# A change to a kernel

A Trainium2 kernel in raw Bass for eight cores. Each change is traced through the code before it is run; then its result is given, and at the end why.

## The inputs

From the reference program:

~~~python
kernel_name = 'mk_perceiver_d1_seqx_r2_bfb7d6'
~~~

The reference program's inputs, by name, type and shape, before any split over the cores:

~~~text
x: float32 [16, 64, 512]
ctx_768: float32 [16, 512, 384]
L0_xattn_Wq: float32 [512, 512]
L0_xattn_bq: float32 [512]
L0_xattn_Wk: float32 [384, 512]
L0_xattn_bk: float32 [512]
L0_xattn_Wv: float32 [384, 512]
L0_xattn_bv: float32 [512]
L0_xattn_Wo: float32 [512, 512]
L0_xattn_bo: float32 [512]
L0_attn_w_qkv: float32 [512, 3072]
L0_attn_w_out: float32 [1024, 512]
L0_attn_b_out: float32 [512]
L0_attn_ln_gamma: float32 [512]
L0_attn_ln_beta: float32 [512]
L0_ffn_W_fc: float32 [2048, 512]
L0_ffn_b_fc: float32 [2048]
L0_ffn_A_fc: float32 [16, 512]
L0_ffn_B_fc: float32 [2048, 16]
L0_ffn_W_proj: float32 [512, 2048]
L0_ffn_b_proj: float32 [512]
L0_ffn_A_proj: float32 [16, 2048]
L0_ffn_B_proj: float32 [512, 16]
~~~

## The kernel

This version passes the check below. Parts that the changes do not touch are left out, as marked.

~~~python
from contextlib import ExitStack
import numpy as np
import concourse.bass as bass
from concourse import mybir
from concourse.alu_op_type import AluOpType as ALU
ACT = mybir.ActivationFunctionType
F32 = mybir.dt.float32
F32R = mybir.dt.float32r
I32 = mybir.dt.int32
X, XY = mybir.AxisListType.X, mybir.AxisListType.XY
MAX = bass.bass_isa.ReduceOp.max
CORES = 8
P = 128
DMA = 16
BANK = 512
SBUF_FROM, SBUF_TO = 16512, 229144
B, Q, S, D, C = 2, 64, 512, 512, 384
TOK = B * Q
DC, CC, SC = D // P, C // P, S // P
HEADS, LHEADS, DH = 16, 32, 32
PAIRS = HEADS // 2
INNER = LHEADS * DH
G = INNER // P
F = 2048
FT = F // P
R = 16
LR = 32
SCALE = DH ** -0.5
CLAMP = 10000.0
REST = 1792
RESTS = 14
RING = 6
BY_VECTOR = (0, 6, 10)
VW = DH + 1
BY_SCALAR = 10
NANS = B * PAIRS + RESTS - len(BY_VECTOR)
QMAX = 127.0
MAGIC = 1.5 * 2.0 ** 23
LORA = 2.0
NORM_EPS = (1e-5, 1e-5, 1e-6, 1e-5)
PIECES = (4, 5, 0, 1, 2, 3)
class Arena:
    def __init__(self, nc, at, to):
        self.nc, self.at, self.to = nc, at, to
    def place(self, name, shape, dtype=F32):
        size = 4 * int(np.prod(shape[1:]))
        t = self.nc.alloc_sbuf_tensor_at(name, shape, dtype, offset=self.at)
        self.last = self.at
        self.at += -(-size // 32) * 32
        assert self.at <= self.to, (name, self.at, self.to)
        return t
    def over(self, name, shape, dtype):
        return self.nc.alloc_sbuf_tensor_at(name, shape, dtype, offset=self.last)
def perceiver(nc, a, out):
    with ExitStack() as st:
        def sem(name):
            return st.enter_context(nc.semaphore(name))
        pairs = [st.enter_context(nc.psum_tensor(f"banks{i}", [P, 2, BANK], F32)) for i in range(4)]
        keep = Arena(nc, SBUF_FROM, SBUF_TO)
        place = keep.place
        resid = place("resid", [P, D])
        ident = place("ident", [P, P])
        ones = place("ones", [P, P])
        xn = place("xn", [P, D])
        outs = keep.over("outs", [P, B, D // 2], F32)
        xnT = place("xnT", [P, DC, TOK])
        bo_rows = place("bo_rows", [P, D])
        col_biases = place("col_biases", [P, 3, DC])
        bq, bk, bv = (col_biases[:, i, :] for i in range(3))
# ... lines 70 to 76 left out
        bounds = [place(f"bounds{i}", [P, 1]) for i in range(2)]
        rawmax = [place(f"rawmax{i}", [P, 1]) for i in range(2)]
        negmax = [place(f"negmax{i}", [P, 1]) for i in range(2)]
        rsum = place("rsum", [P, 4])
        rowmax = [place(f"rowmax{i}", [P, 2, 4]) for i in range(2)]
        rowsum = [place(f"rowsum{i}", [P, 4, 2]) for i in range(2)]
        absmax = place("absmax", [P, 2, 4])
# ... lines 84 to 88 left out
        wq, wo, wqkv = place("wq", [P, DC, D]), place("wo", [P, DC, D]), place("wqkv", [P, 6, DC, BANK])
# ... lines 90 to 123 left out
        work_to = SBUF_TO
        cross = Arena(nc, work_at, work_to)
        keys[0] = cross.place("keys0", [P, PAIRS, S], F32R)
        vals = [cross.place(f"vals{b}", [P, SC, HEADS, VW]) for b in range(B)]
        qT = cross.place("qT", [P, DC, TOK])
        at = cross.over("at", [P, DC, B, Q], F32)
        q_high, q_low = (cross.place(n, [P, PAIRS, B, 2 * Q], F32R) for n in ("q_high", "q_low"))
        probs = [cross.place(f"probs{i}", [P, S]) for i in range(2)]
        probsT = [cross.place(f"probsT{i}", [P, S]) for i in range(2)]
        wv_raw = cross.place("wv_raw", [P, CC, D])
        latent = Arena(nc, work_at, work_to)
        wout = latent.place("wout", [P, G, D])
# ... lines 136 to 142 left out
        U, S_ps, T_ps, O_ps = ([pair[:, i, :] for i in range(2)] for pair in pairs)
# ... lines 144 to 153 left out
        ident_ready, ones_set, consts_set = sem("ident_ready"), sem("ones_set"), sem("consts_set")
# ... lines 155 to 157 left out
        q_ready, bq_scaled, q_biased, q_is_high, q_spread = sem("q_ready"), sem("bq_scaled"), sem("q_biased"), sem("q_is_high"), sem("q_spread")
        unit_ready, k_high, k_low, v_ready = sem("unit_ready"), sem("k_high"), sem("k_low"), sem("v_ready")
        scores_ready, rawmax_ready, max_ready, exp_done, clamped = (sem(n) for n in ("scores_ready", "rawmax_ready", "max_ready", "exp_done", "clamped"))
        turned, pv_ready, sum_inverted, out_taken = (sem(n) for n in ("turned", "pv_ready", "sum_inverted", "out_taken"))
        copied_by_dve, copied_by_act = sem("copied_by_dve"), sem("copied_by_act")
        nan_step, nan_summed = sem("nan_step"), sem("nan_summed")
        uniform_summed, uniform_copied, uniform_turned, uniform_ready, outs_turned, at_biased, at_ready = (sem(n) for n in ("uniform_summed", "uniform_copied", "uniform_turned", "uniform_ready", "outs_turned", "at_biased", "at_ready"))
        y_ready, x_biased, x_ready, beta_added = sem("y_ready"), sem("x_biased"), sem("x_ready"), sem("beta_added")
        piece_ready, piece_copied, lvals_zeroed, lvals_ready = sem("piece_ready"), sem("piece_copied"), sem("lvals_zeroed"), sem("lvals_ready")
        lscores_ready, lmax_ready, shifted, lexp_done = (sem(n) for n in ("lscores_ready", "lmax_ready", "shifted", "lexp_done"))
# ... lines 168 to 178 left out
        UNITS = [(kind, b, u) for b in range(B) for kind in ("keys", "values") for u in range(DC)]
        BESIDE = {0: [6], 1: [7], **{n: [n + 6] for n in range(2, 10)}}
        SEEN_BESIDE_BY_ACT = {1: (2,), 2: (3,), 3: (4,), 4: (5,), 6: (8,), 7: (9,), 8: (12,), 9: (13,)}
        SEEN_BESIDE_BY_DVE = {0: 0, 6: 6, 8: 10}
        WK_PARTS = slice(0, P), slice(P, 2 * P), slice(2 * P, D)
        def own(e):
            return slice(64 * e, 64 * e + 64)
        def unit_bank(w):
            return (U + S_ps)[w] if w < DC else U[w % 2]
        def used_up(w):
            kind, b, u = UNITS[w]
            return (k_low, 2 * (4 * b + u + 1)) if kind == "keys" else (v_ready, 4 * b + u + 1)
        def seen(i):
            pairs_before = sum(i >= v for v in BY_VECTOR)
            if any(i in (v, v + 1) for v in BY_VECTOR):
                return seen_by_dve, pairs_before
            return seen_by_act, i + 1 - 2 * pairs_before
        def turned_copied(n):
            return (copied_by_dve, n + 1) if n < BY_SCALAR else (copied_by_act, n + 1 - BY_SCALAR)
        def output_half(i):
            return slice((1 - i) * D // 2, (2 - i) * D // 2)
        def by_chunk(ap):
            return ap.rearrange("p (c n) -> p c n", c=4)
        def turned_norm(half):
            return norm_banks[half][:, 0:2 * P].rearrange("p (c n) -> p c n", c=2)
        def latent_values(k, b, e):
            to = lvals[b][64 * e:64 * e + 64, 8 * k:8 * k + 8, e, :]
            return to, S_ps[k][64 * b:64 * b + 64, :].rearrange("p (j e d) -> p j e d", j=8, e=2)[:, :, e, :]
        def octet(o):
            return lprobs[:, 4 * (o // 2):4 * (o // 2) + 4, 2 * (o % 2):2 * (o % 2) + 2, :]
        def queries(r):
            return qT[32 * r:32 * r + 32].rearrange("p c (b q) -> p c b q", b=B)
        def placed_queries(t, r, at_rows):
            by_half = t[32 * at_rows:32 * at_rows + 32].rearrange("p (c i) b n -> p c i b n", i=2)
            return by_half[:, :, r // 2, :, (r % 2) * Q:(r % 2 + 1) * Q]
        def high_queries(r, at_rows):
            return placed_queries(q_high, r, at_rows)
        def low_queries(r):
            return placed_queries(q_low, r, r)
        @block.sync
        def _(sp):
            sp.dma_start(wk_raw[:, :, WK_PARTS[0]], a["wk"][:, :, WK_PARTS[0]]).then_inc(wk_loaded[0], DMA)
            for c in range(CC):
                sp.dma_start(ctx_raw[0][:, c, :], a["ctx"][:, 0, c, :]).then_inc(ctx0_loaded[c], DMA)
            for i in (1, 2):
                sp.dma_start(wk_raw[:, :, WK_PARTS[i]], a["wk"][:, :, WK_PARTS[i]]).then_inc(wk_loaded[i], DMA)
            sp.dma_start(resid[:], a["x"]).then_inc(x_loaded, DMA)
            sp.dma_start(col_biases[:], a["col_biases"]).then_inc(cols_loaded, DMA)
            sp.dma_start(wv_raw[:], a["wv"]).then_inc(wv_loaded, DMA)
            sp.dma_start(wq[:], a["wq"]).then_inc(wq_loaded, DMA)
            sp.dma_start(ctx_raw[1][:], a["ctx"][:, 1]).then_inc(ctx1_loaded, DMA)
            for i in range(RESTS):
# ... lines 231 to 233 left out
                if i == 8:
                    sp.dma_start(wo[:], a["wo"]).then_inc(wo_loaded, DMA)
                    sp.dma_start(bo_rows[:], a["bo"].partition_broadcast(P)).then_inc(bo_loaded, DMA)
            for piece, last in zip(PIECES, (9, 9, 11, 12, 13, 13)):
# ... lines 238 to 241 left out
            sp.wait_ge(q_ready, 1)
            sp.dma_start(bout_row[:], a["b_out"].unsqueeze(0)).then_inc(rows_loaded, DMA)
            for n, t in (("gamma", gamma_rows), ("beta", beta_rows), ("b_proj", bproj_rows)):
                sp.dma_start(t[:], a[n].partition_broadcast(P)).then_inc(rows_loaded, DMA)
            sp.dma_start(aT_raw[:], a["aT"]).then_inc(lora_loaded, DMA)
            sp.wait_ge(unit_ready, len(UNITS))
            for i in range(4):
                sp.dma_start(wfc_raw[:, i, :], a["wfc"][:, i, :]).then_inc(wfc_loaded[i], DMA)
            sp.wait_ge(scores_ready, B * PAIRS)
            for i in range(4):
                sp.dma_start(wpj_raw[:, 4 * i:4 * i + 4, 0:D], a["wpj"][:, 4 * i:4 * i + 4, :]).then_inc(wpj_loaded[i], DMA)
# ... lines 253 to 262 left out
        def _(pool):
            pool.memset(ident[:], 0.0).then_inc(ident_ready, 1)
            pool.wait_ge(ident_ready, 1)
            pool.affine_select(out=ident[:], in_=ident[:], compare_op=ALU.not_equal, fill=1.0, base=0,
                               pattern=[[-1, P]], channel_multiplier=1).then_inc(ident_ready, 1)
            pool.memset(q_high[:].bitcast(F32), 0.0).then_inc(consts_set, 1)
            pool.memset(q_low[:].bitcast(F32), 0.0).then_inc(consts_set, 1)
            pool.memset(power[:], -0.5).then_inc(consts_set, 1)
            pool.memset(lowest[:], -CLAMP).then_inc(consts_set, 1)
            for b in range(B):
                pool.memset(vals[b][:, :, :, DH:VW], 1.0).then_inc(consts_set, 1)
            pool.wait_ge(consts_set, 6)
            def invert_deviation(k):
                pool.wait_ge(eps_added, k + 1)
                pool.tensor_tensor(rstd[:], variance[:], power[:], ALU.pow).then_inc(rstd_ready, 1)
            invert_deviation(0)
            pool.wait_ge(bo_loaded, DMA)
            pool.wait_ge(xn_ready, 2)
            pool.tensor_tensor(resid[:], resid[:], bo_rows[:], ALU.add).then_inc(x_biased, 1)
            invert_deviation(1)
            pool.wait_ge(pv_ready, B * PAIRS)
            for b in range(B):
                pool.memset(lvals[b][:], 0.0).then_inc(lvals_zeroed, 1)
            pool.wait_ge(xn_ready, 4)
            pool.wait_ge(rows_loaded, 4 * DMA)
            pool.tensor_tensor(resid[:], resid[:], beta_rows[:], ALU.add).then_inc(beta_added, 1)
            def whole_max(w):
                pool.wait_ge(wmax_ready, w + 1)
                pool.partition_all_reduce(allmax[:, w:w + 1], wmax[:, w:w + 1], P, MAX).then_inc(allmax_ready, 1)
            whole_max(0)
            whole_max(1)
            def low_rows(t, raw, k):
                rows, cols = slice(2 * LR, 3 * LR), slice(k * BANK, (k + 1) * BANK)
                pool.tensor_tensor(t[rows, cols], raw[rows, cols], t[rows, cols].bitcast(F32), ALU.subtract).then_inc(b_low, 1)
            pool.wait_ge(allmax_ready, 2)
            for k in range(F // BANK):
                pool.wait_ge(b_high, k // 2 + 1)
                low_rows(b_fc, bfc_raw, k)
            pool.wait_ge(b_low, F // BANK)
            invert_deviation(2)
            invert_deviation(3)
            pool.wait_ge(xn_ready, 6)
            pool.tensor_tensor(resid[:], resid[:], bproj_rows[:], ALU.add).then_inc(beta_added, 1)
            pool.wait_ge(beta_added, 2)
            pool.wait_ge(b_high, 3)
            low_rows(b_pj, bpj_raw, 0)
        @block.scalar
        def _(act):
            def see_rest(i):
                k = seen(i)[1]
                act.wait_ge(rest_loaded[(i + 2) % RING], (i // RING + 1) * DMA)
                act.activation(rest[(i + 2) % RING][:], rest[(i + 2) % RING][:], ACT.Copy, scale=0.0,
                               accum_out=nansum[:, B * PAIRS + k - 1:B * PAIRS + k]).then_inc(seen_by_act, 1)
            def unit(w):
                kind, b, u = UNITS[w]
                act.wait_ge(unit_ready, w + 1)
                if kind == "keys":
                    for e in range(2):
                        act.activation(keys[b][own(e), 2 * u + e, :], unit_bank(w)[own(e), :], ACT.Identity, bias=bk[own(e), u:u + 1]).then_inc(k_high, 1)
                else:
                    act.copy(vals[b][:, u, :, 0:DH], unit_bank(w)[:].rearrange("p (h d) -> p h d", h=HEADS)).then_inc(v_ready, 1)
            def take_norm(k):
                for half in range(2):
                    act.wait_ge(xn_turned, 2 * k + half + 1)
                    act.copy(xnT[:, 2 * half:2 * half + 2, :], turned_norm(half)).then_inc(xnT_ready, 1)
            def exponentials(n):
                act.wait_ge(max_ready, n + 1)
                if n >= 2:
                    act.wait_ge(turned, n - 1)
                act.activation(bounds[n % 2][:], lowest[:], ACT.Exp, bias=negmax[n % 2][:])
                act.activation(probs[n % 2][:], S_ps[n % 2][:], ACT.Exp, bias=negmax[n % 2][:],
                               accum_out=nansum[:, n:n + 1]).then_inc(exp_done, 1)
            def high_keys_weights(part):
                act.wait_ge(wk_loaded[part], DMA)
                act.copy(wkh[:, :, WK_PARTS[part]], wk_raw[:, :, WK_PARTS[part]]).then_inc(wk_high, 1)
            high_keys_weights(0)
            for c in range(CC):
# ... lines 340 to 348 left out
            act.wait_ge(wv_loaded, DMA)
            act.copy(wvh[:], wv_raw[:]).then_inc(wv_high, 1)
            act.wait_ge(q_ready, 1)
            act.wait_ge(bq_scaled, 1)
            for m in range(DC):
                act.activation(qT[:, m, :], T_ps[0][:, m * P:(m + 1) * P], ACT.Identity, bias=bqs[:, m:m + 1], scale=SCALE).then_inc(q_biased, 1)
            act.wait_ge(q_biased, DC)
            act.wait_ge(consts_set, 6)
            for r in range(4):
                act.copy(high_queries(r, r), queries(r)).then_inc(q_is_high, 1)
                if r == 1:
                    unit(3)
# ... lines 361 to 363 left out
                act.activation(cth[1][:, c, :], ctx_raw[1][:, c, :], ACT.Copy, accum_out=ctxsum[:, c, 1:2]).then_inc(ctx_high, 1)
            def copy_turned(n):
                act.wait_ge(turned, n + 1)
                act.wait_ge(pv_ready, n - 1)
                act.copy(probsT[n % 2][:], T_ps[n % 2][:]).then_inc(copied_by_act, 1)
            unit(5)
            for n in range(B * PAIRS):
                exponentials(n)
# ... lines 372 to 379 left out
            act.wait_ge(y_ready, 2)
            act.copy(ones_row[:], ones[0:1, :]).then_inc(bout_split, 1)
            act.copy(bout_high[:], bout_row[:]).then_inc(bout_split, 1)
            take_norm(1)
            def piece(k):
                act.wait_ge(piece_ready, k + 1)
                i = (0, 2, 1, 3)[k]
                act.copy(qkT[:, 4 * i:4 * i + 4, :], by_chunk((S_ps + T_ps)[k][:])).then_inc(piece_copied, 1)
            def values(k):
                act.wait_ge(piece_ready, 5 + k)
                act.wait_ge(lvals_zeroed, B)
                for e in range(2):
                    to, bank = latent_values(k, 0, e)
                    act.copy(to, bank).then_inc(lvals_ready, 1)
            def lexp(o):
                act.wait_ge(shifted, o + 1)
                heads = octet(o).rearrange("p g r k -> p g (r k)")
                act.activation(heads, heads, ACT.Exp, scale=SCALE).then_inc(lexp_done, 1)
            def copy_lturned(o):
                act.wait_ge(lturned, o + 1)
                act.copy(lprobsT[:, 4 * o:4 * o + 4, :], by_chunk(T_ps[o % 2][:])).then_inc(lturned_copied, 1)
            def take_louts(half):
                act.wait_ge(lpv_ready, 2 * half + 2)
                act.copy(louts[:, 4 * half:4 * half + 4, :], by_chunk(S_ps[half][:])).then_inc(louts_ready, 1)
            def fc_round(i):
                act.activation(wfc_raw[:, i, :], wfc_raw[:, i, :], ACT.Copy, scale=winv[:, 0:1], bias=MAGIC).then_inc(fc_rounded, 1)
            def pj_round(i):
                act.activation(wpj_raw[:, 4 * i:4 * i + 4, 0:D], wpj_raw[:, 4 * i:4 * i + 4, 0:D], ACT.Copy, scale=winv[:, 1:2], bias=MAGIC).then_inc(pj_rounded, 1)
# ... lines 408 to 443 left out
            def gelu(k):
                act.wait_ge(h_ready, k + 1)
                act.activation(h_rows[:, k * BANK:(k + 1) * BANK], (U + S_ps)[k][:], ACT.Gelu, scale=hscale[:]).then_inc(gelu_done, 1)
            def high(k):
                act.wait_ge(h_turned, k + 1)
                act.copy(h_high[:, 4 * k:4 * k + 4, :], by_chunk((T_ps + U)[k][:])).then_inc(h_is_high, 1)
# ... lines 450 to 456 left out
        def _(dve):
            def half_statistics(src, half):
                dve.bn_stats(stats[:, half, :], src).then_inc(half_seen, 1)
            def moments_of_halves(k):
                dve.wait_ge(half_seen, 2 * k + 2)
                dve.bn_aggr(moments[:], stats[:]).then_inc(moments_ready, 1)
                dve.wait_ge(moments_ready, k + 1)
                dve.tensor_scalar(variance[:], moments[:, 1:2], NORM_EPS[k], None, ALU.add).then_inc(eps_added, 1)
            def statistics(k):
                for half in range(2):
                    half_statistics(resid[:, half * D // 2:(half + 1) * D // 2], half)
                moments_of_halves(k)
                dve.wait_ge(rstd_ready, k + 1)
            def normalise():
                for half in range(2):
                    cols = slice(half * D // 2, (half + 1) * D // 2)
                    dve.tensor_scalar(xn[:, cols], resid[:, cols], moments[:, 0:1], rstd[:], ALU.subtract, ALU.mult).then_inc(xn_ready, 1)
            def low(dst, raw, high, done):
                dve.tensor_tensor(dst, raw, high.bitcast(F32), ALU.subtract).then_inc(done, 1)
            def unit(w):
                kind, b, u = UNITS[w]
                if kind == "keys":
                    dve.wait_ge(k_high, 2 * (4 * b + u + 1))
                    for e in range(2):
                        dve.scalar_tensor_tensor(keys[b][own(1 - e), 2 * u + e, :], unit_bank(w)[own(e), :], bk[own(e), u:u + 1],
                                                 keys[b][own(e), 2 * u + e, :].bitcast(F32), ALU.add, ALU.subtract).then_inc(k_low, 1)
            def see_rest(i):
                first, second = rest[(i + 2) % RING], rest[(i + 3) % RING]
                k = seen(i)[1]
                for n in (i, i + 1):
                    dve.wait_ge(rest_loaded[(n + 2) % RING], (n // RING + 1) * DMA)
                at_k = NANS - len(BY_VECTOR) + k - 1
                dve.scalar_tensor_tensor(first[:], first[:], 0.0, second[:], ALU.mult, ALU.mult, accum_out=nansum[:, at_k:at_k + 1]).then_inc(seen_by_dve, 1)
            dve.memset(ones[:], 1.0).then_inc(ones_set, 1)
            def low_keys_weights(part):
                dve.wait_ge(wk_high, part + 1)
                low(wkl[:, :, WK_PARTS[part]], wk_raw[:, :, WK_PARTS[part]], wkh[:, :, WK_PARTS[part]], wk_low)
            low_keys_weights(0)
# ... lines 495 to 502 left out
            dve.wait_ge(cols_loaded, DMA)
            dve.tensor_scalar(bqs[:], bq, SCALE, None, ALU.mult).then_inc(bq_scaled, 1)
            unit(0)
            unit(1)
# ... lines 507 to 522 left out
            def clamp(n):
                dve.wait_ge(exp_done, n + 1)
                dve.tensor_scalar(probs[n % 2][:], probs[n % 2][:], 1.0, bounds[n % 2][:], ALU.min, ALU.max).then_inc(clamped, 1)
            def copy_turned(n):
                dve.wait_ge(turned, n + 1)
                if n >= 2:
                    dve.wait_ge(pv_ready, n - 1)
                dve.tensor_copy(probsT[n % 2][:], T_ps[n % 2][:]).then_inc(copied_by_dve, 1)
            def take_outputs(g):
                b, half = g // 2, g % 2
                dve.wait_ge(pv_ready, 4 * g + 4)
                o = O_ps[g % 2][:, 0:8 * VW].rearrange("p (j e d) -> p j e d", j=4, e=2)
                dve.reciprocal(rsum[:], o[:, :, 0, DH]).then_inc(sum_inverted, 1)
                dve.wait_ge(sum_inverted, g + 1)
                for e in range(2):
                    rows = slice(64 * e, 64 * e + 64)
                    dst = outs[rows, b, half * P:(half + 1) * P].rearrange("p (h e) -> p h e", h=4)
                    dve.tensor_tensor(dst, o[rows, :, e, 0:DH], rsum[rows].unsqueeze(2).to_broadcast((64, 4, DH)), ALU.mult).then_inc(out_taken, 1)
            def bias_outputs(g):
                b, half = g // 2, g % 2
                chunks = slice(2 * half, 2 * half + 2)
                dve.wait_ge(outs_turned, g + 1)
                dve.tensor_tensor(at[:, chunks, b, :], U[b][:, half * P:(half + 1) * P].rearrange("p (k q) -> p k q", k=2),
                                  bv[:, chunks].unsqueeze(2).to_broadcast((P, 2, Q)), ALU.add).then_inc(at_biased, 1)
            def choose(chunks, batches):
                shape = (P, chunks.stop - chunks.start, batches.stop - batches.start, Q)
                dve.copy_predicated(at[:, chunks, batches], T_ps[0][:, 0:1].bitcast(I32).unsqueeze(1).unsqueeze(2).to_broadcast(shape),
                                    uniform[:, chunks, batches].unsqueeze(3).to_broadcast(shape)).then_inc(at_ready, 1)
            N = B * PAIRS
            maximum(0)
            for n in range(N):
# ... lines 554 to 560 left out
                if n == 0:
                    dve.wait_ge(ctx_high, 2 * CC)
                    low(ctl[1][:], ctx_raw[1][:], cth[1][:], ctx_low)
                    dve.tensor_scalar(ctxmean[:], ctxsum[:], 1.0 / S, None, ALU.mult).then_inc(mean_ready, 1)
                if n in SEEN_BESIDE_BY_DVE:
                    see_rest(SEEN_BESIDE_BY_DVE[n])
                if n % 4 == 2 and n > 4:
                    take_outputs(n // 4 - 1)
                if n == 12:
                    dve.wait_ge(uniform_summed, 1)
                    dve.tensor_copy(uniform_rows[:], U[0][0:B, :]).then_inc(uniform_copied, 1)
                if n == 14:
                    bias_outputs(0)
                    bias_outputs(1)
                    dve.wait_ge(uniform_turned, 1)
                    dve.tensor_tensor(uniform[:], U[0][:, DC * Q:DC * Q + DC * B].rearrange("p (k b) -> p k b", k=DC), bv.unsqueeze(2).to_broadcast((P, DC, B)), ALU.add).then_inc(uniform_ready, 1)
            dve.wait_ge(exp_done, N)
            dve.wait_ge(seen_by_act, RESTS - 2 * len(BY_VECTOR))
            dve.wait_ge(seen_by_dve, len(BY_VECTOR))
            dve.tensor_tensor(isnan[:], nansum[:], nansum[:], ALU.not_equal).then_inc(nan_step, 1)
            dve.wait_ge(nan_step, 1)
            dve.tensor_reduce(anynan[:], isnan[:], X, ALU.max).then_inc(nan_step, 1)
            bias_outputs(2)
            dve.wait_ge(nan_summed, 1)
            dve.wait_ge(uniform_ready, 1)
            dve.wait_ge(at_biased, 3)
            choose(slice(0, 2), slice(0, 2))
            choose(slice(2, 4), slice(0, 1))
            take_outputs(3)
            bias_outputs(3)
            dve.wait_ge(at_biased, 4)
            choose(slice(2, 4), slice(1, 2))
            dve.wait_ge(x_biased, 1)
            for half in range(2):
                cols = slice(half * D // 2, (half + 1) * D // 2)
                dve.wait_ge(y_ready, half + 1)
                dve.tensor_tensor(resid[:, cols], y_banks[half][:, 0:D // 2], resid[:, cols], ALU.add).then_inc(x_ready, 1)
                dve.wait_ge(x_ready, half + 1)
                half_statistics(resid[:, cols], half)
# ... lines 600 to 604 left out
            def lmaximum(o):
                dve.wait_ge(lscores_ready, o + 1)
                s = lscore_banks[o % 2].rearrange("p r (g k) -> p r g k", g=G)[:, :, 4 * (o // 2):4 * (o // 2) + 4, :]
                dve.tensor_reduce(rowmax[o % 2][:], s, X, ALU.max).then_inc(lmax_ready, 1)
                dve.wait_ge(lmax_ready, o + 1)
                dve.tensor_tensor(octet(o).rearrange("p g r k -> p r g k"), s, rowmax[o % 2][:].unsqueeze(3).to_broadcast((P, 2, 4, Q)), ALU.subtract).then_inc(shifted, 1)
            def lnormalise(o):
                dve.wait_ge(lexp_done, o + 1)
                dve.tensor_reduce(rowsum[o % 2][:], octet(o), X, ALU.add).then_inc(lsum_step, 1)
                dve.wait_ge(lsum_step, 2 * o + 1)
                dve.reciprocal(rowsum[o % 2][:], rowsum[o % 2][:]).then_inc(lsum_step, 1)
                dve.wait_ge(lsum_step, 2 * o + 2)
                dve.tensor_tensor(octet(o), octet(o), rowsum[o % 2][:].unsqueeze(3).to_broadcast((P, 4, 2, Q)), ALU.mult).then_inc(lnormed, 1)
            def values(k):
                dve.wait_ge(piece_ready, 5 + k)
                dve.wait_ge(lvals_zeroed, B)
                for e in range(2):
                    to, bank = latent_values(k, 1, e)
                    dve.tensor_copy(to, bank).then_inc(lvals_ready, 1)
            def part_max(w, i, raw, loaded, axes=X):
                dve.wait_ge(loaded, DMA)
                dve.tensor_reduce(absmax[:, w, i:i + 1], raw, axes, ALU.max, apply_absolute_value=True).then_inc(part_seen, 1)
            def fc_part(i):
                part_max(0, i, wfc_raw[:, i, :], wfc_loaded[i])
            def fc_whole(i):
                dve.wait_ge(fc_rounded, i + 1)
                dve.tensor_scalar(wfc[:, i, :], wfc_raw[:, i, :], MAGIC, None, ALU.subtract).then_inc(fc_ready, 1)
            def pj_whole(i):
                dve.wait_ge(pj_rounded, i + 1)
                dve.tensor_scalar(wpj[:, 4 * i:4 * i + 4, 0:D], wpj_raw[:, 4 * i:4 * i + 4, 0:D], MAGIC, None, ALU.subtract).then_inc(pj_ready, 1)
            def pj_part(i):
                part_max(1, i, wpj_raw[:, 4 * i:4 * i + 4, 0:D], wpj_loaded[i], XY)
            def whole_max(w):
                dve.wait_ge(part_seen, 4 * w + 4)
                dve.tensor_reduce(wmax[:, w:w + 1], absmax[:, w, :], X, ALU.max).then_inc(wmax_ready, 1)
# ... lines 640 to 728 left out
        def _(pe):
            def unit(w):
                kind, b, u = UNITS[w]
                if w >= DC:
                    pe.wait_ge(*used_up(w - (DC if w < DC + 2 else 2)))
                cols = slice(u * P, (u + 1) * P)
                if kind == "keys":
                    ops = [(l[:, c, cols], r[:, c, :]) for c in range(CC) for l, r in ((wkh, cth[b]), (wkl, cth[b]), (wkh, ctl[b]))]
                else:
                    ops = [(l[:, c, cols], r[:, c, :]) for c in range(CC) for l, r in ((cth[b], wvh), (cth[b], wvl), (ctl[b], wvh))]
                if w < 3:
                    pe.wait_ge(wk_low, w + 1)
                if w == DC:
                    pe.wait_ge(wv_low, 1)
                if w == 2 * DC:
                    pe.wait_ge(ctx_low, CC + 1)
                for k, (l, r) in enumerate(ops):
                    if w == 0 and k % 3 == 0:
                        pe.wait_ge(ctx_low, k // 3 + 1)
                    mm = pe.matmul(unit_bank(w)[:], l, r, start=(k == 0), stop=(k == len(ops) - 1))
                mm.then_inc(unit_ready, 1)
            def turn_norm(k):
                for half in range(2):
                    pe.wait_ge(xn_ready, 2 * k + half + 1)
                    for c in range(2):
                        at_c = (2 * half + c) * P
                        mm = pe.transpose(norm_banks[half][:, c * P:(c + 1) * P], xn[:, at_c:at_c + P], ident[:])
                    mm.then_inc(xn_turned, 1)
            def keep_warm(times, bank=S_ps[1]):
                for _ in range(times):
                    pe.matmul(bank[:, 0:P], ones[:], ones[:], start=True, stop=True)
# ... lines 760 to 784 left out
            def turn_probs(n):
                pe.wait_ge(clamped, n + 1)
                if n >= 2:
                    pe.wait_ge(*turned_copied(n - 2))
                for c in range(SC):
                    mm = pe.transpose(T_ps[n % 2][:, c * P:(c + 1) * P], probs[n % 2][:, c * P:(c + 1) * P], ident[:])
                mm.then_inc(turned, 1)
            def weighted_values(n):
                b, j, g = n // PAIRS, n % PAIRS, n // 4
                pe.wait_ge(*turned_copied(n))
                pe.wait_ge(v_ready, 4 * b + 4)
                if j % 4 == 0 and g >= 2:
                    pe.wait_ge(out_taken, 2 * (g - 1))
                for c in range(SC):
                    pair = vals[b][:, c].rearrange("p (g e j) d -> p g j e d", g=2, e=2)[:, j // 4, j % 4]
                    mm = pe.matmul(O_ps[g % 2][:, (j % 4) * 2 * VW:(j % 4 + 1) * 2 * VW], probsT[n % 2][:, c * P:(c + 1) * P], pair,
                                   start=(c == 0), stop=(c == SC - 1))
                mm.then_inc(pv_ready, 1)
            def turn_outputs(g):
                b, half = g // 2, g % 2
                pe.wait_ge(out_taken, 2 * (g + 1))
                pe.transpose(U[b][:, half * P:(half + 1) * P], outs[:, b, half * P:(half + 1) * P], ident[:]).then_inc(outs_turned, 1)
            def uniform_values(c):
                pe.wait_ge(mean_ready, 1)
                pe.wait_ge(*used_up(len(UNITS) - 2))
                mm = pe.matmul(U[0][0:B, :], ctxmean[:, c, :], wv_raw[:, c, :], start=(c == 0), stop=(c == CC - 1))
                if c == CC - 1:
                    mm.then_inc(uniform_summed, 1)
            def turn_uniform():
                pe.wait_ge(uniform_copied, 1)
                for k in range(DC):
                    mm = pe.transpose(U[0][:, DC * Q + k * B:DC * Q + (k + 1) * B], uniform_rows[:, k * P:(k + 1) * P], ident[0:B, 0:B])
                mm.then_inc(uniform_turned, 1)
            def project_attention(half, chunks):
                for k in chunks:
                    mm = pe.matmul(y_banks[half][:, 0:D // 2], at[:, k].rearrange("p b q -> p (b q)"), wo[:, k, half * D // 2:(half + 1) * D // 2], start=(k == 0), stop=(k == DC - 1))
                    if k == DC - 1:
                        mm.then_inc(y_ready, 1)
            N = B * PAIRS
            scores(0)
            unit(5)
            for n in range(N):
# ... lines 827 to 832 left out
                    keep_warm(2, U[1])
                if n >= 1:
                    turn_probs(n - 1)
                if n >= 2:
                    weighted_values(n - 2)
                if 10 <= n < 10 + CC:
                    uniform_values(n - 10)
                if n == 13:
                    turn_uniform()
                    turn_outputs(0)
                    turn_outputs(1)
            turn_probs(N - 1)
            weighted_values(N - 2)
            turn_outputs(2)
            pe.wait_ge(nan_step, 2)
            pe.matmul(T_ps[0][:, 0:1], ones[:], anynan[:], start=True, stop=True).then_inc(nan_summed, 1)
            weighted_values(N - 1)
            pe.wait_ge(wo_loaded, DMA)
            pe.wait_ge(at_ready, 2)
            project_attention(0, range(0, 2))
            turn_outputs(3)
            project_attention(1, range(0, 2))
            pe.wait_ge(at_ready, 3)
            project_attention(0, range(2, 4))
            project_attention(1, range(2, 4))
            keep_warm(12)
            turn_norm(1)
            keep_warm(2)
            def piece(k, beside=None):
                pe.wait_ge(wqkv_loaded[PIECES[k]], DMA)
                for m in range(4):
# ... lines 864 to 869 left out
                    if beside is not None:
                        lscores(beside, m)
            def values(k, beside=None):
                pe.wait_ge(wqkv_loaded[PIECES[4 + k]], DMA)
                pe.wait_ge(piece_copied, k + 1)
# ... lines 875 to 954 left out
            def add_lora(k):
                if k == 0:
                    pe.wait_ge(u_packed, 2)
                pe.wait_ge(b_low, k + 1)
                pe.matmul((U + S_ps)[k][:], u_fc[:], b_fc[:, k * BANK:(k + 1) * BANK], start=False, stop=True).then_inc(h_ready, 1)
            def turn_hidden(k):
                pe.wait_ge(gelu_done, k + 1)
                for i in range(4):
                    f = 4 * k + i
                    mm = pe.transpose((T_ps + U)[k][:, i * P:(i + 1) * P], h_rows[:, f * P:(f + 1) * P], ident[:])
                mm.then_inc(h_turned, 1)
# ... lines 966 to 974 left out
            def output_lora(half):
                bank = (S_ps[1], O_ps[1])[half]
                pe.matmul(bank[:, 0:D // 2], u_pj[:], b_pj[:, output_half(half)], start=(half == 0), stop=True).then_inc(z_ready, 1)
            hidden(0)
            pe.wait_ge(unscale_ready, 1)
            pe.transpose(T_ps[1][0:LR, 0:TOK], unscale[:], ident[:]).then_inc(unscale_turned, 1)
            pe.wait_ge(a_low, 2)
            parts = [(aT[:, c, 0:R], x[:, c, :]) for x in (xT_high, xT_low) for c in range(DC)] + [(aT[:, c, R:2 * R], xT_high[:, c, :]) for c in range(DC)]
# ... lines 983 to 1002 left out
            pe.wait_ge(u_step, 4)
            pe.transpose(S_ps[0][0:R, 0:TOK], u_rows[:], ident[:]).then_inc(u_ready, 1)
            project(2, 1)
            project(3, 1, range(2))
# ... lines 1007 to 1011 left out
SHAPES = {
# ... lines 1013 to 1016 left out
}
def chunks(w):
    return np.ascontiguousarray(w.reshape(-1, P, w.shape[1]).transpose(1, 0, 2))
def by_pair_group(v):
    return v.reshape(2, 4, 2, DH, *v.shape[1:]).swapaxes(1, 2).reshape(v.shape)
def pieces(w):
    blocks = w.reshape(DC, P, 6, BANK).transpose(1, 2, 0, 3)
    placed = np.empty_like(blocks)
    placed[:, list(PIECES)] = blocks[:, [0, 2, 1, 3, 4, 5]]
    return np.ascontiguousarray(placed)
def three_times(rows):
    padded = np.zeros((3, LR, rows.shape[1]), rows.dtype)
    padded[:, :len(rows)] = rows
    return padded.reshape(3 * LR, -1)
def columns(v):
    return v.reshape(DC, P).T
def kernel(x, ctx_768, L0_xattn_Wq, L0_xattn_bq, L0_xattn_Wk, L0_xattn_bk, L0_xattn_Wv, L0_xattn_bv, L0_xattn_Wo, L0_xattn_bo,
# ... lines 1034 to 1036 left out
    from concourse.bass_utils import run_bass_kernel_spmd
    x, ctx = np.asarray(x), np.asarray(ctx_768)
    every = {
        "wk": chunks(np.asarray(L0_xattn_Wk)), "wv": chunks(by_pair_group(np.asarray(L0_xattn_Wv).T).T), "wq": chunks(np.asarray(L0_xattn_Wq)),
        "wo": chunks(by_pair_group(np.asarray(L0_xattn_Wo))),
        "col_biases": np.ascontiguousarray(np.stack([columns(np.asarray(L0_xattn_bq)), columns(np.asarray(L0_xattn_bk)),
                                                     columns(by_pair_group(np.asarray(L0_xattn_bv)))], axis=1)),
        "bo": np.asarray(L0_xattn_bo), "b_out": np.asarray(L0_attn_b_out), "gamma": np.asarray(L0_attn_ln_gamma),
        "beta": np.asarray(L0_attn_ln_beta), "b_proj": np.asarray(L0_ffn_b_proj),
        "wqkv": pieces(np.asarray(L0_attn_w_qkv)),
# ... lines 1047 to 1052 left out
    for core in range(CORES):
# ... lines 1054 to 1062 left out
    args = {name: nc.dram_tensor(f"{name}_dram", shape, F32, kind="ExternalInput").ap() for name, shape in SHAPES.items()}
    out = nc.dram_tensor("out_dram", (P, D), F32, kind="ExternalOutput").ap()
# ... lines 1065 to 1068 left out
~~~

## The check

Each version is built for the chip and then run in the instruction-level simulator with its race detector on. The run must end, and the outputs must be finite and agree with the reference within bounds. A version can fail by a data race, a semaphore race, a deadlock, NaN or inf, wrong values, a read of memory that it has not written, or a refusal by the build. The simulator fills memory that was never written with NaN and refuses most reads of bytes that still belong to an earlier tile.

## Change 1, to the kernel above

~~~diff
--- before.py
+++ after.py
@@ -31,7 +31,6 @@
 RESTS = 14
 RING = 6
 BY_VECTOR = (0, 6, 10)
-VW = DH + 1
 BY_SCALAR = 10
 NANS = B * PAIRS + RESTS - len(BY_VECTOR)
 QMAX = 127.0
@@ -62,7 +61,7 @@
         ident = place("ident", [P, P])
         ones = place("ones", [P, P])
         xn = place("xn", [P, D])
-        outs = keep.over("outs", [P, B, D // 2], F32)
+        probsT_2 = keep.over("probsT2", [P, S], F32)
         xnT = place("xnT", [P, DC, TOK])
         bo_rows = place("bo_rows", [P, D])
         col_biases = place("col_biases", [P, 3, DC])
@@ -77,7 +76,7 @@
         bounds = [place(f"bounds{i}", [P, 1]) for i in range(2)]
         rawmax = [place(f"rawmax{i}", [P, 1]) for i in range(2)]
         negmax = [place(f"negmax{i}", [P, 1]) for i in range(2)]
-        rsum = place("rsum", [P, 4])
+        rsum = [place(f"rsum{i}", [P, Q]) for i in range(2)]
         rowmax = [place(f"rowmax{i}", [P, 2, 4]) for i in range(2)]
         rowsum = [place(f"rowsum{i}", [P, 4, 2]) for i in range(2)]
         absmax = place("absmax", [P, 2, 4])
@@ -124,12 +123,12 @@
         work_to = SBUF_TO
         cross = Arena(nc, work_at, work_to)
         keys[0] = cross.place("keys0", [P, PAIRS, S], F32R)
-        vals = [cross.place(f"vals{b}", [P, SC, HEADS, VW]) for b in range(B)]
+        vals = [cross.place(f"vals{b}", [P, SC, HEADS, DH]) for b in range(B)]
         qT = cross.place("qT", [P, DC, TOK])
         at = cross.over("at", [P, DC, B, Q], F32)
         q_high, q_low = (cross.place(n, [P, PAIRS, B, 2 * Q], F32R) for n in ("q_high", "q_low"))
         probs = [cross.place(f"probs{i}", [P, S]) for i in range(2)]
-        probsT = [cross.place(f"probsT{i}", [P, S]) for i in range(2)]
+        probsT = [cross.place(f"probsT{i}", [P, S]) for i in range(2)] + [probsT_2]
         wv_raw = cross.place("wv_raw", [P, CC, D])
         latent = Arena(nc, work_at, work_to)
         wout = latent.place("wout", [P, G, D])
@@ -158,10 +157,10 @@
         q_ready, bq_scaled, q_biased, q_is_high, q_spread = sem("q_ready"), sem("bq_scaled"), sem("q_biased"), sem("q_is_high"), sem("q_spread")
         unit_ready, k_high, k_low, v_ready = sem("unit_ready"), sem("k_high"), sem("k_low"), sem("v_ready")
         scores_ready, rawmax_ready, max_ready, exp_done, clamped = (sem(n) for n in ("scores_ready", "rawmax_ready", "max_ready", "exp_done", "clamped"))
-        turned, pv_ready, sum_inverted, out_taken = (sem(n) for n in ("turned", "pv_ready", "sum_inverted", "out_taken"))
+        turned, pv_ready, sum_inverted, out_scaled = (sem(n) for n in ("turned", "pv_ready", "sum_inverted", "out_scaled"))
         copied_by_dve, copied_by_act = sem("copied_by_dve"), sem("copied_by_act")
         nan_step, nan_summed = sem("nan_step"), sem("nan_summed")
-        uniform_summed, uniform_copied, uniform_turned, uniform_ready, outs_turned, at_biased, at_ready = (sem(n) for n in ("uniform_summed", "uniform_copied", "uniform_turned", "uniform_ready", "outs_turned", "at_biased", "at_ready"))
+        uniform_summed, uniform_copied, uniform_turned, uniform_ready, at_biased, at_ready = (sem(n) for n in ("uniform_summed", "uniform_copied", "uniform_turned", "uniform_ready", "at_biased", "at_ready"))
         y_ready, x_biased, x_ready, beta_added = sem("y_ready"), sem("x_biased"), sem("x_ready"), sem("beta_added")
         piece_ready, piece_copied, lvals_zeroed, lvals_ready = sem("piece_ready"), sem("piece_copied"), sem("lvals_zeroed"), sem("lvals_ready")
         lscores_ready, lmax_ready, shifted, lexp_done = (sem(n) for n in ("lscores_ready", "lmax_ready", "shifted", "lexp_done"))
@@ -195,6 +194,9 @@
             return seen_by_act, i + 1 - 2 * pairs_before
         def turned_copied(n):
             return (copied_by_dve, n + 1) if n < BY_SCALAR else (copied_by_act, n + 1 - BY_SCALAR)
+        CHUNKS = B * DC
+        def probs_taken(n):
+            return pv_ready, (n - 3) // 2 + 1
         def output_half(i):
             return slice((1 - i) * D // 2, (2 - i) * D // 2)
         def by_chunk(ap):
@@ -269,9 +271,7 @@
             pool.memset(q_low[:].bitcast(F32), 0.0).then_inc(consts_set, 1)
             pool.memset(power[:], -0.5).then_inc(consts_set, 1)
             pool.memset(lowest[:], -CLAMP).then_inc(consts_set, 1)
-            for b in range(B):
-                pool.memset(vals[b][:, :, :, DH:VW], 1.0).then_inc(consts_set, 1)
-            pool.wait_ge(consts_set, 6)
+            pool.wait_ge(consts_set, 4)
             def invert_deviation(k):
                 pool.wait_ge(eps_added, k + 1)
                 pool.tensor_tensor(rstd[:], variance[:], power[:], ALU.pow).then_inc(rstd_ready, 1)
@@ -280,7 +280,7 @@
             pool.wait_ge(xn_ready, 2)
             pool.tensor_tensor(resid[:], resid[:], bo_rows[:], ALU.add).then_inc(x_biased, 1)
             invert_deviation(1)
-            pool.wait_ge(pv_ready, B * PAIRS)
+            pool.wait_ge(pv_ready, CHUNKS)
             for b in range(B):
                 pool.memset(lvals[b][:], 0.0).then_inc(lvals_zeroed, 1)
             pool.wait_ge(xn_ready, 4)
@@ -320,7 +320,7 @@
                     for e in range(2):
                         act.activation(keys[b][own(e), 2 * u + e, :], unit_bank(w)[own(e), :], ACT.Identity, bias=bk[own(e), u:u + 1]).then_inc(k_high, 1)
                 else:
-                    act.copy(vals[b][:, u, :, 0:DH], unit_bank(w)[:].rearrange("p (h d) -> p h d", h=HEADS)).then_inc(v_ready, 1)
+                    act.copy(vals[b][:, u], unit_bank(w)[:].rearrange("p (h d) -> p h d", h=HEADS)).then_inc(v_ready, 1)
             def take_norm(k):
                 for half in range(2):
                     act.wait_ge(xn_turned, 2 * k + half + 1)
@@ -353,7 +353,7 @@
             for m in range(DC):
                 act.activation(qT[:, m, :], T_ps[0][:, m * P:(m + 1) * P], ACT.Identity, bias=bqs[:, m:m + 1], scale=SCALE).then_inc(q_biased, 1)
             act.wait_ge(q_biased, DC)
-            act.wait_ge(consts_set, 6)
+            act.wait_ge(consts_set, 4)
             for r in range(4):
                 act.copy(high_queries(r, r), queries(r)).then_inc(q_is_high, 1)
                 if r == 1:
@@ -364,8 +364,8 @@
                 act.activation(cth[1][:, c, :], ctx_raw[1][:, c, :], ACT.Copy, accum_out=ctxsum[:, c, 1:2]).then_inc(ctx_high, 1)
             def copy_turned(n):
                 act.wait_ge(turned, n + 1)
-                act.wait_ge(pv_ready, n - 1)
-                act.copy(probsT[n % 2][:], T_ps[n % 2][:]).then_inc(copied_by_act, 1)
+                act.wait_ge(*probs_taken(n))
+                act.copy(probsT[n % 3][:], T_ps[n % 2][:]).then_inc(copied_by_act, 1)
             unit(5)
             for n in range(B * PAIRS):
                 exponentials(n)
@@ -525,25 +525,17 @@
                 dve.tensor_scalar(probs[n % 2][:], probs[n % 2][:], 1.0, bounds[n % 2][:], ALU.min, ALU.max).then_inc(clamped, 1)
             def copy_turned(n):
                 dve.wait_ge(turned, n + 1)
-                if n >= 2:
-                    dve.wait_ge(pv_ready, n - 1)
-                dve.tensor_copy(probsT[n % 2][:], T_ps[n % 2][:]).then_inc(copied_by_dve, 1)
-            def take_outputs(g):
-                b, half = g // 2, g % 2
-                dve.wait_ge(pv_ready, 4 * g + 4)
-                o = O_ps[g % 2][:, 0:8 * VW].rearrange("p (j e d) -> p j e d", j=4, e=2)
-                dve.reciprocal(rsum[:], o[:, :, 0, DH]).then_inc(sum_inverted, 1)
-                dve.wait_ge(sum_inverted, g + 1)
-                for e in range(2):
-                    rows = slice(64 * e, 64 * e + 64)
-                    dst = outs[rows, b, half * P:(half + 1) * P].rearrange("p (h e) -> p h e", h=4)
-                    dve.tensor_tensor(dst, o[rows, :, e, 0:DH], rsum[rows].unsqueeze(2).to_broadcast((64, 4, DH)), ALU.mult).then_inc(out_taken, 1)
-            def bias_outputs(g):
-                b, half = g // 2, g % 2
-                chunks = slice(2 * half, 2 * half + 2)
-                dve.wait_ge(outs_turned, g + 1)
-                dve.tensor_tensor(at[:, chunks, b, :], U[b][:, half * P:(half + 1) * P].rearrange("p (k q) -> p k q", k=2),
-                                  bv[:, chunks].unsqueeze(2).to_broadcast((P, 2, Q)), ALU.add).then_inc(at_biased, 1)
+                if n >= 3:
+                    dve.wait_ge(*probs_taken(n))
+                dve.tensor_copy(probsT[n % 3][:], T_ps[n % 2][:]).then_inc(copied_by_dve, 1)
+            def take_outputs(t):
+                b, k = t // DC, t % DC
+                dve.wait_ge(pv_ready, t + 1)
+                dve.reciprocal(rsum[t % 2][:], O_ps[t % 2][:, Q:2 * Q]).then_inc(sum_inverted, 1)
+                dve.wait_ge(sum_inverted, t + 1)
+                dve.tensor_tensor(at[:, k, b, :], O_ps[t % 2][:, 0:Q], rsum[t % 2][:], ALU.mult).then_inc(out_scaled, 1)
+                dve.wait_ge(out_scaled, t + 1)
+                dve.tensor_scalar(at[:, k, b, :], at[:, k, b, :], bv[:, k:k + 1], None, ALU.add).then_inc(at_biased, 1)
             def choose(chunks, batches):
                 shape = (P, chunks.stop - chunks.start, batches.stop - batches.start, Q)
                 dve.copy_predicated(at[:, chunks, batches], T_ps[0][:, 0:1].bitcast(I32).unsqueeze(1).unsqueeze(2).to_broadcast(shape),
@@ -564,14 +556,12 @@
                     dve.tensor_scalar(ctxmean[:], ctxsum[:], 1.0 / S, None, ALU.mult).then_inc(mean_ready, 1)
                 if n in SEEN_BESIDE_BY_DVE:
                     see_rest(SEEN_BESIDE_BY_DVE[n])
-                if n % 4 == 2 and n > 4:
-                    take_outputs(n // 4 - 1)
+                if n % 2 == 0 and n > 3:
+                    take_outputs(n // 2 - 2)
                 if n == 12:
                     dve.wait_ge(uniform_summed, 1)
                     dve.tensor_copy(uniform_rows[:], U[0][0:B, :]).then_inc(uniform_copied, 1)
                 if n == 14:
-                    bias_outputs(0)
-                    bias_outputs(1)
                     dve.wait_ge(uniform_turned, 1)
                     dve.tensor_tensor(uniform[:], U[0][:, DC * Q:DC * Q + DC * B].rearrange("p (k b) -> p k b", k=DC), bv.unsqueeze(2).to_broadcast((P, DC, B)), ALU.add).then_inc(uniform_ready, 1)
             dve.wait_ge(exp_done, N)
@@ -580,16 +570,15 @@
             dve.tensor_tensor(isnan[:], nansum[:], nansum[:], ALU.not_equal).then_inc(nan_step, 1)
             dve.wait_ge(nan_step, 1)
             dve.tensor_reduce(anynan[:], isnan[:], X, ALU.max).then_inc(nan_step, 1)
-            bias_outputs(2)
+            take_outputs(CHUNKS - 2)
             dve.wait_ge(nan_summed, 1)
             dve.wait_ge(uniform_ready, 1)
-            dve.wait_ge(at_biased, 3)
-            choose(slice(0, 2), slice(0, 2))
-            choose(slice(2, 4), slice(0, 1))
-            take_outputs(3)
-            bias_outputs(3)
-            dve.wait_ge(at_biased, 4)
-            choose(slice(2, 4), slice(1, 2))
+            dve.wait_ge(at_biased, CHUNKS - 1)
+            choose(slice(0, 3), slice(0, 2))
+            choose(slice(3, 4), slice(0, 1))
+            take_outputs(CHUNKS - 1)
+            dve.wait_ge(at_biased, CHUNKS)
+            choose(slice(3, 4), slice(1, 2))
             dve.wait_ge(x_biased, 1)
             for half in range(2):
                 cols = slice(half * D // 2, (half + 1) * D // 2)
@@ -789,21 +778,20 @@
                 for c in range(SC):
                     mm = pe.transpose(T_ps[n % 2][:, c * P:(c + 1) * P], probs[n % 2][:, c * P:(c + 1) * P], ident[:])
                 mm.then_inc(turned, 1)
-            def weighted_values(n):
-                b, j, g = n // PAIRS, n % PAIRS, n // 4
-                pe.wait_ge(*turned_copied(n))
+            def weighted_values(t):
+                b, k = t // DC, t % DC
+                pe.wait_ge(*turned_copied(2 * t))
+                pe.wait_ge(*turned_copied(2 * t + 1))
                 pe.wait_ge(v_ready, 4 * b + 4)
-                if j % 4 == 0 and g >= 2:
-                    pe.wait_ge(out_taken, 2 * (g - 1))
-                for c in range(SC):
-                    pair = vals[b][:, c].rearrange("p (g e j) d -> p g j e d", g=2, e=2)[:, j // 4, j % 4]
-                    mm = pe.matmul(O_ps[g % 2][:, (j % 4) * 2 * VW:(j % 4 + 1) * 2 * VW], probsT[n % 2][:, c * P:(c + 1) * P], pair,
-                                   start=(c == 0), stop=(c == SC - 1))
+                if t >= 2:
+                    pe.wait_ge(out_scaled, t - 1)
+                for part in range(2):
+                    for c in range(SC):
+                        for i in range(4):
+                            probs_of = probsT[(2 * t + i // 2) % 3][:, c * P + i % 2 * Q:c * P + (i % 2 + 1) * Q]
+                            weights = ones[:, 0:DH] if part else vals[b][:, c, 4 * k + i, :]
+                            mm = pe.matmul(O_ps[t % 2][DH * i:DH * (i + 1), part * Q:(part + 1) * Q], weights, probs_of, start=(c == 0), stop=(c == SC - 1))
                 mm.then_inc(pv_ready, 1)
-            def turn_outputs(g):
-                b, half = g // 2, g % 2
-                pe.wait_ge(out_taken, 2 * (g + 1))
-                pe.transpose(U[b][:, half * P:(half + 1) * P], outs[:, b, half * P:(half + 1) * P], ident[:]).then_inc(outs_turned, 1)
             def uniform_values(c):
                 pe.wait_ge(mean_ready, 1)
                 pe.wait_ge(*used_up(len(UNITS) - 2))
@@ -833,28 +821,23 @@
                     keep_warm(2, U[1])
                 if n >= 1:
                     turn_probs(n - 1)
-                if n >= 2:
-                    weighted_values(n - 2)
+                if n % 2 == 1 and n >= 3:
+                    weighted_values(n // 2 - 1)
                 if 10 <= n < 10 + CC:
                     uniform_values(n - 10)
                 if n == 13:
                     turn_uniform()
-                    turn_outputs(0)
-                    turn_outputs(1)
             turn_probs(N - 1)
-            weighted_values(N - 2)
-            turn_outputs(2)
             pe.wait_ge(nan_step, 2)
             pe.matmul(T_ps[0][:, 0:1], ones[:], anynan[:], start=True, stop=True).then_inc(nan_summed, 1)
-            weighted_values(N - 1)
+            weighted_values(CHUNKS - 1)
             pe.wait_ge(wo_loaded, DMA)
             pe.wait_ge(at_ready, 2)
-            project_attention(0, range(0, 2))
-            turn_outputs(3)
-            project_attention(1, range(0, 2))
+            project_attention(0, range(0, 3))
+            project_attention(1, range(0, 3))
             pe.wait_ge(at_ready, 3)
-            project_attention(0, range(2, 4))
-            project_attention(1, range(2, 4))
+            project_attention(0, range(3, 4))
+            project_attention(1, range(3, 4))
             keep_warm(12)
             turn_norm(1)
             keep_warm(2)
@@ -1017,8 +1000,6 @@
 }
 def chunks(w):
     return np.ascontiguousarray(w.reshape(-1, P, w.shape[1]).transpose(1, 0, 2))
-def by_pair_group(v):
-    return v.reshape(2, 4, 2, DH, *v.shape[1:]).swapaxes(1, 2).reshape(v.shape)
 def pieces(w):
     blocks = w.reshape(DC, P, 6, BANK).transpose(1, 2, 0, 3)
     placed = np.empty_like(blocks)
@@ -1037,10 +1018,10 @@
     from concourse.bass_utils import run_bass_kernel_spmd
     x, ctx = np.asarray(x), np.asarray(ctx_768)
     every = {
-        "wk": chunks(np.asarray(L0_xattn_Wk)), "wv": chunks(by_pair_group(np.asarray(L0_xattn_Wv).T).T), "wq": chunks(np.asarray(L0_xattn_Wq)),
-        "wo": chunks(by_pair_group(np.asarray(L0_xattn_Wo))),
+        "wk": chunks(np.asarray(L0_xattn_Wk)), "wv": chunks(np.asarray(L0_xattn_Wv)), "wq": chunks(np.asarray(L0_xattn_Wq)),
+        "wo": chunks(np.asarray(L0_xattn_Wo)),
         "col_biases": np.ascontiguousarray(np.stack([columns(np.asarray(L0_xattn_bq)), columns(np.asarray(L0_xattn_bk)),
-                                                     columns(by_pair_group(np.asarray(L0_xattn_bv)))], axis=1)),
+                                                     columns(np.asarray(L0_xattn_bv))], axis=1)),
         "bo": np.asarray(L0_xattn_bo), "b_out": np.asarray(L0_attn_b_out), "gamma": np.asarray(L0_attn_ln_gamma),
         "beta": np.asarray(L0_attn_ln_beta), "b_proj": np.asarray(L0_ffn_b_proj),
         "wqkv": pieces(np.asarray(L0_attn_w_qkv)),
~~~

### Trace

1. The hunks in order.
 - `VW` goes. `outs` over `xn` becomes `probsT_2` over `xn`. `rsum` becomes two [P, Q] tiles. `vals` loses its ones column. `probsT` gets three slots.
 - `out_taken` and `outs_turned` go and `out_scaled` arrives. `CHUNKS` = 8 and `probs_taken` are new. `consts_set` goes from 6 to 4. Pool waits `pv_ready` 8 instead of 16.
 - ACT copies whole value rows, and `copy_turned` on ACT and DVE uses `n % 3`.
 - `take_outputs(t)` writes `at` straight from `O_ps`. `bias_outputs` goes, and the `choose` slices become 0:3 and 3:4.
 - PE `weighted_values(t)` covers two pairs. `turn_outputs` goes, the tail of the PE loop is reordered, and `project_attention` ranges change.
 - On the host, `by_pair_group` goes.

2. Are the new bytes in place? `xn` is [P, 512] fp32 and `probsT_2` is [P, 512] fp32, both 2048 bytes. `vals` shrinks from 8448 to 8192 bytes per batch, 512 in all; `rsum` grows from 32 to 512. The total does not grow. The lower `at` could sit differently against latent tiles, whose placing is in left-out lines; nothing is concluded from that.

3. Does slot 2 collide with `xn`? It is written first by `copy_turned(2)` after `turned` reaches 3, an increment of a PE transpose. `turn_norm(0)` feeds the query projection, so its PE reads precede the scores, and MATMULs complete in program order as the Trainium skill's TensorE page states. Later, `normalise` for the second norm needs statistics that follow `y_ready`, after every `weighted_values`. Closed.

4. Is each `probsT` slot free when rewritten? Copy n replaces n-3, used by chunk (n-3)//2, and the wait is `pv_ready` at (n-3)//2+1. n=3 waits 1, n=4 waits 1, n=5 waits 2, n=10 waits 4, n=15 waits 7. These match; for n below 3 DVE skips the wait.

5. Can that wait deadlock? On PE, chunk 0 comes at n=3 after `turn_probs(2)` and needs copies 0 and 1. Copy 3 needs `turn_probs(3)` at n=4, after chunk 0. In the middle, chunk 3 at n=9 needs copies 6 and 7, and copy 10 needs `pv_ready` 4 from it. Last, chunk 6 at n=15 needs copies 12 and 13, and copy 15 needs `pv_ready` 7. DVE `take_outputs(5)` at n=14 needs chunk 5, issued at PE n=13. No cycle shows in the printed lines.

6. Do heads map right? The old layout swapped (j, e) within groups on the host, and the kernel undid it, so pair j holds heads 2j and 2j+1. Now head 4k+i takes pair 2t + i//2 and columns (i%2)*64, with t = 4b+k. Output partitions 32i to 32i+31 of chunk k are inner dims 128k+32i+d, matching unpermuted `wo` and `bv`. Values agree.

7. Do the accumulation flags hold? The four i write quadrants 0 to 3 of one bank, and the Trainium skill's PSUM page says groups in different quadrants are independent. Part 1 starts in columns 64 to 127 after part 0 finished all four c, so cleared bits harm nothing. `ones[:, 0:DH]` gives each of the 32 partitions the row sum. `ones` was set by DVE long before the `clamped` waits.

8. Is `O_ps[t % 2]` free? Chunk t waits `out_scaled` t-1, the multiply of chunk t-2, which follows its reciprocal. In `take_outputs` the same-engine dependences on `rsum` and `at` have waits. Each DVE operation has at most one PSUM tensor input. Legal and ordered.

9. Is `at` over `qT` written too early, now at n=4 rather than 14? `take_outputs(0)` waits `pv_ready` 1, which needs scores of pairs 0 and 1. By `placed_queries` pair 0 takes rows r=0,1 and pair 1 takes r=2,3, so all of `queries(r)` is needed by those scores. The exact waits in `scores` are left out.

10. Do `choose` and projection cover? `at_biased` 7 covers chunks 0 to 2 of both batches and chunk 3 of batch 0; `at_ready` 2, then 3, matches the ranges. Fine.

11. Removed waits at the PE tail. Before, `weighted_values(N - 2)` stood ahead of the NaN matmul, with `pe.wait_ge(*turned_copied(n))` at n=14. Now the order is `turn_probs(N - 1)`, `pe.wait_ge(nan_step, 2)`, `pe.matmul(T_ps[0][:, 0:1], ones[:], anynan[:], ...)`, then `weighted_values(CHUNKS - 1)`, which holds the waits for copies 14 and 15. What is in `T_ps[0]` then? `turn_probs(14)` wrote it, and ACT reads it in `act.copy(probsT[2][:], T_ps[0][:])`, since 14 >= `BY_SCALAR`.

12. Does anything earlier order that copy before the matmul?
 - `turn_probs(15)` waits `clamped` 16 and `turned_copied(13)` = (`copied_by_act`, 4); copy 14 makes it 5.
 - Chunk 6 waits copies 12 and 13.
 - `nan_step` 2 rests on DVE: `exp_done` 16, `seen_by_act` 8, `seen_by_dve` 3. The eight ACT sightings all lie at loop trips n up to 9.
 - `take_outputs(5)` on DVE needs only copies 10 and 11. `take_outputs(6)` comes after `nan_step` 2.

13. Does `exp_done` 16 carry copy 14 with it? Only if ACT issues copy 14 before `exponentials(15)`. The ACT call sites of `copy_turned` are left out. `exponentials(n)` opens each trip and waits `turned` at n-1 only, 14 for n=15. PE issues `turn_probs(14)` in its trip 15, so the pipelined place for copy 14 is after `exponentials(15)`. No printed line forces it earlier. In that order copy 14 waits `turned` 15 while DVE, freed by `exp_done` 16, runs a clamp and small NaN operations. PE then writes column 0 of `T_ps[0]` with ACT's 512-column read unordered: same bytes, same bank and quadrants.

14. Weighing. Slots, head order, flags, `O_ps` reuse and `choose` close. The fault left is the NaN matmul on `T_ps[0]` without the wait for ACT's copy 14. It is a missing order, which the race detector reports whatever the timing; wrong values would only be its consequence. The reservation is the hidden ACT call site. The forecast is a data race on that PSUM bank.

Verdict before the run: it fails with a data race (chance of passing: 12 in 100).

### Result

The version failed with a data race.

~~~text
PsumBankConflict: PSUM bank conflict (core 0): PE WRITE(banks2) and the earlier Activation READ(banks2) both use PSUM bank 4, partitions 0-31, and nothing orders them: the earlier instruction is Activation instruction #89 and engine PE is only synchronized with Activation instructions through #88.
Prior Instruction I-456 : ACT TensorCopy wait:S[pv_ready]>=6 out=[dt.float32@probsT2_53_set:[[512, 128], [1, 512]]] in=[dt.float32@banks2_set:[[1024, 128], [1, 512]]]  update:S[copied_by_act]++1
Current Instruction I-1642 :  PE Matmult wait:S[nan_step]>=2 out=[dt.float32@banks2_set:[[1024, 128], [1, 1]]] in=[dt.float32@anynan_65_set:[[1, 128], [1, 1]], dt.float32@ones_51_set:[[128, 128], [1, 128]]] start_tensor_calc=True stop_tensor_calc=True tile_size=(128, 128) tile_position=(0, 0)  update:S[nan_summed]++1
~~~

## Trying a fix

Steps 11 to 13 found this fault. ACT I-456, which reads `banks2` into `probsT2` behind `pv_ready` 6, is copy 14, and PE I-1642 is the NaN matmul. PE needs `copied_by_act` 5 first; waiting there keeps the matmul ahead of the last chunk.

~~~diff
--- before.py
+++ after.py
@@ -829,4 +829,5 @@
                     turn_uniform()
             turn_probs(N - 1)
+            pe.wait_ge(*turned_copied(N - 2))
             pe.wait_ge(nan_step, 2)
             pe.matmul(T_ps[0][:, 0:1], ones[:], anynan[:], start=True, stop=True).then_inc(nan_summed, 1)
~~~

`turned_copied(14)` is `copied_by_act` 5, so the copy's read of `T_ps[0]` ends before column 0 is written. The wait cannot close a cycle: copy 14 needs `turned` 15 and `pv_ready` 6, both from PE work issued earlier, and ACT is past `exponentials(15)` by then, since `turn_probs(15)` has already waited `clamped` 16, which follows `exp_done` 16. The risk is a second fault hidden in left-out lines, such as the early writes of `at` over `qT` or latent tiles placed over the cross tiles; those look ordered, so a pass is likely. Chance of passing: 87 in 100.

The patched version passed the check.

The run confirms that the one added wait closes the race and that neither a deadlock nor a second fault shows behind it, though the patched version was not run on a chip. It cures the fault: PE waits for the very copy whose source it overwrites. Only a start of the NaN matmul ahead of that copy is given up; the race was that nothing ordered the two. That the early writes of `at` and the latent tiles "look ordered" was a guess at left-out lines.

## Why change 1 failed

The rule comes from the message and the Trainium skill's PSUM page: a TensorE write and a ScalarE read of one bank and quadrant need a semaphore between them. In the passing kernel `weighted_values(N - 2)` stood before the NaN matmul, and its `pe.wait_ge(*turned_copied(n))` made PE wait for copy 14.

If the two overlap on a chip, that page gives an error with status 1004 and mostly wrong data for the reader; an overlap on this kernel is not run.

The trace in hindsight. The forecast was right, by the true cause. Steps 11 to 13 decided it: the moved `turned_copied` wait, the bank, the copy into slot 2 and the missing order hold. Recounted: `copied_by_act` is 4 for copy 13 and 5 for copy 14; `seen_by_act` must reach 14 - 2*3 = 8.

Step 13 rested on left-out lines for where ACT calls `copy_turned`; the message settles that PE is synchronised only through the ACT instruction before the copy. Step 9 left the waits in `scores` open, and step 2 the placing of latent tiles; the patched version, which differs by one line, shows that neither fails the check.

To carry over. When a matmul group is moved later on the PE queue, list the waits inside it and check whether an instruction it used to precede, here one reusing a PSUM bank that ACT reads, relied on one of them.
